# A change to a kernel

A Trainium2 kernel in raw Bass. Each change is traced through the code before it is run; then its result is given, and at the end why.

## The inputs

From the reference program:

~~~python
kernel_name = 'mk_lm_tower_d1_tok_ids256_r4_b7be50'
~~~

The reference program's inputs, by name, type and shape:

~~~text
x: int32 [2, 2048]
L0_tok_ple_table: float32 [32000, 512]
L0_attn_ln_g: float32 [64]
L0_attn_ln_b: float32 [64]
L0_attn_in_w: float32 [256, 64]
L0_attn_conv_w: float32 [128, 4]
L0_attn_conv_b: float32 [128]
L0_attn_out_w: float32 [64, 256]
L0_attn_f_in_w: float32 [256, 128]
L0_attn_f_conv_w: float32 [128, 4]
L0_attn_f_conv_b: float32 [128]
L0_attn_f_xproj_w: float32 [40, 128]
L0_attn_f_dt_w: float32 [128, 8]
L0_attn_f_dt_b: float32 [128]
L0_attn_f_Alog: float32 [128, 16]
L0_attn_f_D: float32 [128]
L0_attn_f_out_w: float32 [128, 128]
L0_attn_b_in_w: float32 [256, 128]
L0_attn_b_conv_w: float32 [128, 4]
L0_attn_b_conv_b: float32 [128]
L0_attn_b_xproj_w: float32 [40, 128]
L0_attn_b_dt_w: float32 [128, 8]
L0_attn_b_dt_b: float32 [128]
L0_attn_b_Alog: float32 [128, 16]
L0_attn_b_D: float32 [128]
L0_attn_b_out_w: float32 [128, 128]
L0_ffn_router_w: float32 [32, 64]
L0_ffn_router_b: float32 [32]
L0_ffn_W1: float32 [32, 64, 16]
L0_ffn_b1: float32 [32, 16]
L0_ffn_W2: float32 [32, 16, 64]
L0_ffn_b2: float32 [32, 64]
~~~

## The kernel

This version passes the check below. Parts that the changes do not touch are left out, as marked.

~~~python
from contextlib import ExitStack
import numpy as np
import concourse.bass as bass
from concourse import mybir
from concourse.alu_op_type import AluOpType as ALU
ACT = mybir.ActivationFunctionType
F32 = mybir.dt.float32
BF16 = mybir.dt.bfloat16
I32 = mybir.dt.int32
AX = mybir.AxisListType.X
P = 128
T = 512
NQ = 4
NR = 4
BIG = float(2.0 ** 120)
EPS = 1e-5
REV = slice(None, None, -1)
class Chain:
    def __init__(self, eng, sem):
        self.eng, self.sem, self.base, self.k = eng, sem, 0, 0
    def mark(self, ins):
        ins.then_inc(self.sem, 1)
        self.k += 1
    def wait(self):
        self.eng.wait_ge(self.sem, self.base + self.k)
    def step(self, ins):
        self.mark(ins)
        self.wait()
    def loop(self, start, end, body, per):
        base, k0 = self.base, self.k
        with self.eng.Fori(start, end) as i:
            self.base, self.k = base + k0 + (i - start) * per, 0
            body(i)
            assert self.k == per, self.k
        self.base, self.k = base, k0 + (end - start) * per
def build(nc, ins, out):
    x, table = ins["x"], ins["L0_tok_ple_table"]
    B, L = x.shape
    V, HID = table.shape
    DM = ins["L0_attn_ln_g"].shape[0]
    DH = ins["L0_attn_conv_w"].shape[0]
    NS = ins["L0_attn_f_Alog"].shape[1]
    R = ins["L0_attn_f_dt_w"].shape[1]
    E, _, H = ins["L0_ffn_W1"].shape
    SLICE = 3
    NTOK = B * L
    TILES = NTOK // P
    TB = TILES // B
    TC = T // P
    NCH = NTOK // T
    CB = L // T
    NBLK = E * H // P
    UNITS = 2 * NCH
    ARENA = 88 * 256
    DIRS = ("f", "b")
    assert DH == P and NQ * 32 == DH and NR * 4 == NS and 2 * DM == P
    with ExitStack() as ctx:
        def sb(name, shape, dt=F32):
            return ctx.enter_context(nc.sbuf_tensor(name, shape, dt))
        sems = {}
        def sem(name):
            if name not in sems:
                sems[name] = ctx.enter_context(nc.semaphore(name))
            return sems[name]
        ps = ctx.enter_context(nc.psum_tensor("ps", [P, 8, T], F32))
        bc_dram = nc.dram_tensor("bc_dram", (2, 2 * NS, NTOK), F32, kind="Internal").ap()
# ... lines 67 to 69 left out
        wT = sb("wT", [P, 16, P])
        gate_wT = sb("gate_wT", [DM, P])
        router_wT = sb("router_wT", [DM + 1, E])
# ... lines 73 to 81 left out
        w1 = sb("w1", [DM, E, H])
        b1 = sb("b1", [P, NBLK])
        w2 = sb("w2", [P, NBLK, DM])
        b2 = sb("b2", [E, DM])
        pick = sb("pick", [E + 1, NBLK, P], BF16)
        rank = sb("rank", [P, E])
# ... lines 88 to 90 left out
        gate = sb("gate", [P, NTOK])
        PADW = L + 3
# ... lines 93 to 97 left out
        ohTb = sb("ohTb", [E + 1, T], BF16)
        arena = sb("arena", [P, ARENA])
        def carve(of, at, *shape, rows=P):
            n = int(np.prod(shape))
            v = of[0:rows, at:at + n]
            if len(shape) > 1:
                names = "abcd"[:len(shape)]
                v = v.rearrange(f"p ({' '.join(names)}) -> p {' '.join(names)}",
                                **{k: s for k, s in zip(names, shape)})
            return v, at + n
# ... lines 108 to 137 left out
        hc, a = carve(arena, a, 2, NR, T)
        rep, a = carve(arena, a, B, 2, NR, T)
        assert a <= ARENA
        EXTRA = 2 * T + 4 * TC * DM
        extra = sb("extra", [P, EXTRA])
        bc_sb, _ = carve(extra, 0, 2, T, rows=2 * NS)
        ga, a = carve(extra, 0, 2, T)
        h1, a = carve(extra, a, TC, DM)
        sq3, a = carve(extra, a, TC, DM)
        lg, a = carve(extra, a, TC, E)
        oh, a = carve(extra, a, TC, E)
        mx, a = carve(extra, a, TC)
        mx2, a = carve(extra, a, TC)
        assert a <= EXTRA
        xs0 = xs[:, 0].rearrange("p d w -> p (d w)")
        hid, a = carve(xs0, 0, NBLK, T)
        xfT, a = carve(xs0, a, T, rows=DM + 1)
        ohT, a = carve(xs0, a, T, rows=E)
        h1b, a = carve(xs0, a, TC, DM)
        xc3, a = carve(xs0, a, TC, DM)
        xf, a = carve(xs0, a, TC, DM)
        fin, a = carve(xs0, a, TC, DM)
        assert a <= 2 * PADW
        def conv_wT(d, k):
            return wT[:, 2 + 4 * d + k, :]
        def flat(ap):
            return ap.rearrange("p a b -> p (a b)")
        A = lambda n: ins["L0_attn_" + n]
        loads = []
        def load(dst, src):
            loads.append((dst, src))
# ... lines 169 to 187 left out
        F = lambda n: ins["L0_ffn_" + n]
# ... lines 189 to 195 left out
        NLN = 2 * B
        UPD = NCH
        PAIR = 2 * NQ * NR
        def bank(b, tile):
            return 3 + (NQ * NR * b + tile) % 3
        def bank_age(b, tile):
            at = NQ * NR * b + tile
            return next(n for n in range(1, PAIR) if (at - n) % PAIR % 3 == at % 3)
        SIDE, SIDE2 = 2, 7
        def xs_at(d, i, b, shift=0):
            return xs[:, d, b, bass.ds((i - CB * d) * T + shift, T)]
        def z_at(d, i, b):
            return z[:, d, bass.ds((i - CB * d) * T + b * L, T)]
        def follows(d, i, b):
            if b == 0:
                return d, i, 1
            return (1 if isinstance(i, int) and i == CB - 1 else d), i + 1, 0
        def is_unit(i, b, *units):
            return isinstance(i, int) and 2 * i + b in units
        def a2_items(i, b):
            u = 2 * i + b
            if isinstance(i, int) and i == CB - 1:
                return [(u + UPD, 1, i + CB, b)]
            return [(u * 2 + 2, 0, i + 1, b), (u * 2 + 3, 1, i + CB, b)]
        def a2_before(i, b):
            if is_unit(i, b, 0):
                return None
            pi, pb = (i, 0) if b else (i - 1, 1)
            m = (pi * 2 + pb) + UPD if isinstance(pi, int) and pi == CB - 1 else (pi * 2 + pb) * 2 + 3
            return m, 1, pi + CB, pb
        def c_chunk(i, b, lag):
            bb = (b + lag) % 2
            j = i - CB - (lag - b + 1) // 2
            m = j * 2 + bb
            return None if isinstance(m, int) and not 0 <= m < NCH else (m, j, bb)
        def tokens(j, bb):
            return j * -1 + (CB * bb + CB - 1)
        def wait(eng, name, value):
            if not (isinstance(value, int) and value <= 0):
                eng.wait_ge(sem(name), value)
# ... lines 236 to 246 left out
            def body(i):
                unit(1, i, 1)
                unit(1, i + 1, 0)
# ... lines 250 to 261 left out
            def store_bc(item, d, i, b):
                k = b if isinstance(i, int) and i == 0 else d
                to = bc_dram[d, :, bass.ds(i * T + (b * L - CB * d * T), T)]
                sp.wait_ge(sem("bc_in_sbuf"), item + 1)
                sp.dma_start(to, bc_sb[:, k, :]) \
                  .then_inc(sem(f"bc_in_dram_{k}"), 16)
# ... lines 268 to 280 left out
            def store(m, j, bb):
                to = out.rearrange("b (t p) d -> p (b t) d", p=P)[:, bass.ds(tokens(j, bb) * TC, TC), :]
                sp.wait_ge(sem("fin_ready"), m + 2)
                sp.dma_start(to, fin) \
                  .then_inc(sem("out_done"), 16)
# ... lines 286 to 289 left out
            def unit(d, i, b):
                if not is_unit(i, b, 0, UNITS - 1):
                    load_rep(*follows(d, i, b))
                if d == 0 or is_unit(i, b, UPD):
                    if a2_before(i, b):
                        store_bc(*a2_before(i, b))
                if d == 0 and not (isinstance(i, int) and i == CB - 1):
                    store_bc(*a2_items(i, b)[0])
                if d and c_chunk(i, b, 3):
                    store(*c_chunk(i, b, 3))
# ... lines 300 to 302 left out
            sp.wait_ge(sem("out_done"), 16 * (NCH + 1))
# ... lines 304 to 306 left out
            def fill_where(view, pattern, base, fill):
                ch.step(pool.affine_select(out=view, in_=view, compare_op=ALU.not_equal, fill=fill,
                                           base=base, pattern=pattern, channel_multiplier=1))
# ... lines 310 to 329 left out
            def softplus(unit, b):
                pool.wait_ge(sem("sp_c"), unit + 1)
                pool.tensor_tensor(l_, l_, e_, ALU.subtract).then_inc(sem("sp_log1p"), 1)
                pool.wait_ge(sem("sp_log1p"), unit + 1)
                pool.tensor_tensor(dt[:, b], v_, l_, ALU.add).then_inc(sem("dt_ready"), 1)
            def by_c(i, b, q):
                done = (2 * i + b) * NQ + q
                if q == 0:
                    pool.wait_ge(sem(f"rep_in_{b}"), i * 64 + 64)
                if not (is_unit(i, b, 0) and q < 2):
                    pool.wait_ge(sem("summed"), done - 1)
                pool.wait_ge(sem("scans"), done * NR + NR)
                pool.tensor_tensor(flat(hc[:, q % 2]), flat(hs[:, q % 2]), flat(rep[:, b, 1]), ALU.mult) \
                    .then_inc(sem("hc_ready"), 1)
            def unit(d, i, b):
                for q in range(NQ):
                    by_c(i, b, q)
                    if q == 0 and not is_unit(i, b, UNITS - 1):
                        softplus(2 * i + b + 1, 1 - b)
# ... lines 349 to 351 left out
        def _(pe):
# ... lines 353 to 357 left out
            def turn(slot, src, at=0):
                k, m = src.shape[0], src.shape[1]
                return pe.transpose(ps[0:m, slot // 4, (slot % 4) * P + at:(slot % 4) * P + at + k],
                                    src, ident[0:k, 0:k])
# ... lines 362 to 383 left out
                def turn_chunk(c):
                    n = CB * b + c
                    if n >= 2:
                        pe.wait_ge(sem("uT_act"), n - 1)
                        pe.wait_ge(sem("uT_dve"), n - 1)
                    for t in range(TC):
                        tr = pe.transpose(ps[:, c % 2, t * P:t * P + P], flat(u2d[:, TB * b + TC * c + t]), ident[:])
                    tr.then_inc(sem("turned"), 1)
# ... lines 392 to 408 left out
            def a2_conv(m, d, i, b):
                wait(pe, "bc_in_sbuf", m)
                for k in range(4):
                    mm = pe.matmul(ps[:, SIDE, :], conv_wT(d, k), xs_at(d, i, b, k),
                                   start=(k == 0), stop=(k == 3))
                mm.then_inc(sem("xs_ps"), 1)
            def a2_z(m, d, i, b, free):
                wait(pe, *free)
                pe.matmul(ps[:, SIDE2, :], wT[:, 10 + d, :], xs_at(d, i, b, 3),
                          start=True, stop=True).then_inc(sem("z_ps"), 1)
            def a2_bc(m, d, i, b):
                pe.wait_ge(sem("xs_ready"), m + 1)
                pe.matmul(ps[:, SIDE, :], wT[:, 15, :],
                          xs_at(d, i, b), start=True, stop=True).then_inc(sem("bc_ps"), 1)
            for b in range(B):
                stage_a1(b)
            pe.wait_ge(sem("act_ready"), NCH)
            pe.wait_ge(sem("act_r_ready"), NCH)
            pe.wait_ge(sem("gate_ready"), NCH)
            for b in range(B):
                a2_conv(b, 0, 0, b)
                a2_z(b, 0, 0, b, ("z_ready", b))
                a2_bc(b, 0, 0, b)
            def pre(d, i, b, free):
                wait(pe, *free)
                pe.matmul(ps[:, SIDE2, :], dtproj[:, d, :], xs_at(d, i, b), start=True, stop=True) \
                  .then_inc(sem("pre_ps"), 1)
            def spread_group(i, b, q):
                done = (2 * i + b) * NQ + q
                if q == 0:
                    pe.wait_ge(sem("du_ready"), 2 * i + b + 1)
                wait(pe, "dbu_ready", done)
                pe.matmul(ps[:, 1, :], spread[:, q, :], du[:, b], start=True, stop=True) \
                  .then_inc(sem("du_spread"), 1)
                if q == 0:
                    pe.wait_ge(sem("dt_ready"), 2 * i + b + 1)
                wait(pe, "decay_ready", done * NR)
                pe.matmul(ps[:, 0, :], spread[:, q, :], dt[:, b], start=True, stop=True) \
                  .then_inc(sem("dt_spread"), 1)
            def nsum(d, i, b, q):
                if q == 0:
                    wait(pe, "yz_ready", 2 * i + b)
                    pe.matmul(ps[:, 6, :], skip[:, d, :], xs_at(d, i, b),
                              start=True, stop=False, skip_group_check=True)
                pe.wait_ge(sem("hc_ready"), (2 * i + b) * NQ + q + 1)
                for r in range(NR):
                    mm = pe.matmul(ps[32 * q:32 * q + 32, 6, :], fold[:], hc[:, q % 2, r],
                                   start=False, stop=(r == NR - 1), skip_group_check=True)
                mm.then_inc(sem("summed"), 1)
            def c_front(s, m, j, bb):
                if s == 3:
                    wait(pe, "softplus_a", m + UPD + 3 if not isinstance(m, int) else min(m + UPD + 3, UNITS))
                    wait(pe, "logits_read", m)
                    pe.matmul(ps[:, SIDE2, :], wT[:, 12, :], z[:, 0, bass.ds(tokens(j, bb) * T, T)],
                              start=True, stop=True).then_inc(sem("dir_out"), 1)
                if s == 4:
                    pe.wait_ge(sem("gated"), m * 2 + 1)
                    pe.wait_ge(sem("yz_ready"), m + UPD + 1)
                    pe.matmul(ps[:, SIDE2, :], wT[:, 13, :], z[:, 1, bass.ds(j * T + bb * L, T)],
                              start=True, stop=True).then_inc(sem("dir_out"), 1)
                if s == 5:
                    pe.wait_ge(sem("gated"), m * 2 + 2)
                    for t in range(TC):
                        for d in range(2):
                            mm = pe.matmul(ps[:, SIDE2, t * DM:t * DM + DM], ga[:, d, t * P:t * P + P],
                                           wT[:, 14, DM * d:DM * d + DM], start=(d == 0), stop=(d == 1))
                    mm.then_inc(sem("attn_ps"), 1)
            def c_middle(s, m, j, bb):
                if s == 1:
                    if isinstance(m, int) and m >= NCH - 3:
                        pe.wait_ge(sem("h1_sum"), m + 1)
                    else:
                        pe.wait_ge(sem("softplus_a"), m + UPD + 4)
                    pe.wait_ge(sem("xf_ready"), m + 1)
                    for h in range(TC // 2):
                        tr = pe.transpose(ps[:, SIDE2, h * P:h * P + P], flat(xf[:, 2 * h:2 * h + 2]), ident[:])
                    tr.then_inc(sem("xfT_ps"), 1)
                if s == 2:
                    pe.wait_ge(sem("xfT_ready"), m * 2 + 2)
                    for t in range(TC):
                        mm = pe.matmul(ps[:, SIDE2, t * E:t * E + E], xfT[:, t * P:t * P + P], router_wT[:],
                                       start=True, stop=True)
                    mm.then_inc(sem("logits_ps"), 1)
                if s == 3:
                    pe.wait_ge(sem("choice_ready"), m + 1)
                    pe.wait_ge(sem("fin_ready"), m + 1)
                    for t in range(TC):
                        tr = pe.transpose(ps[0:E, SIDE, t * P:t * P + P], oh[:, t], ident[:])
                    tr.then_inc(sem("choice_ps"), 1)
                if s >= 4:
                    k = s - 4
                    if k == 0:
                        pe.wait_ge(sem("choiceT_bf16"), m + 1)
                    else:
                        pe.wait_ge(sem("hidden"), m * NBLK + k)
                    pe.matmul(ps[:, SIDE, :], pick[:, k, :], ohTb[:], start=True, stop=False)
                    pe.matmul(ps[:, SIDE, :], w1[:, 8 * k:8 * k + 8, :].rearrange("p e h -> p (e h)"),
                              xfT[0:DM, :], start=False, stop=True).then_inc(sem("hidden_ps"), 1)
            def c_end(s, m, j, bb):
                if s < 2:
                    if s == 0:
                        pe.wait_ge(sem("hidden"), m * NBLK + NBLK)
                    for t in range(2 * s, 2 * s + 2):
                        for k in range(NBLK):
                            pe.matmul(ps[:, SIDE, t * DM:t * DM + DM], hid[:, k, t * P:t * P + P], w2[:, k, :],
                                      start=(k == 0), stop=False)
                        mm = pe.matmul(ps[:, SIDE, t * DM:t * DM + DM], ohT[:, t * P:t * P + P], b2[:],
                                       start=False, stop=True)
                    if s == 1:
                        mm.then_inc(sem("moe_ps"), 1)
            def c_slot(i, b, s):
                for lag, step in ((3, c_end), (2, c_middle), (1, c_front)):
                    if c_chunk(i, b, lag):
                        step(s, *c_chunk(i, b, lag))
            def unit(d, i, b):
                nd, ni, nb = follows(d, i, b)
                for s in range(2 * NQ):
                    q = s // 2
                    if s % 2 == 0:
                        spread_group(i, b, q)
                    elif q >= 2:
                        nsum(d, i, b, q - 2)
                    elif b:
                        nsum(d, i, 0, q + 2)
                    elif not is_unit(i, b, 0):
                        nsum(0 if is_unit(i, b, UPD) else d, i - 1, 1, q + 2)
                    if s == 0 and not is_unit(i, b, UNITS - 1):
                        if d == 0:
                            items = a2_items(i, b)
                            pre(nd, ni, nb, ("z_ready", items[0][0]))
                        elif is_unit(i, b, UPD, UPD + 1):
                            pre(nd, ni, nb, ("z_ready", 2 * UPD))
                        else:
                            pre(nd, ni, nb, ("h1_sum", (i - CB) * 2 + b - 1))
                    if d == 0 or is_unit(i, b, UPD):
                        if s == 0 and a2_before(i, b):
                            a2_bc(*a2_before(i, b))
                    if d == 0:
                        items = a2_items(i, b)
                        read = ("softplus_a", 2 * i + b + 2)
                        if len(items) == 2:
                            if s == 1:
                                a2_conv(*items[0])
                                a2_z(*items[0], read)
                            if s == 4:
                                a2_bc(*items[0])
                        if s == 5:
                            a2_conv(*items[-1])
                            a2_z(*items[-1], ("z_ready", items[-1][0]) if len(items) == 2 else read)
                    else:
                        c_slot(i, b, s)
            pe.wait_ge(sem("z_ready"), B)
            pre(0, 0, 0, ("z_ready", B))
            units(pe, unit)
# ... lines 563 to 568 left out
        def _(act_e):
            def ln_squares(ordinal, xc, sq):
                act_e.wait_ge(sem("ln_centred"), ordinal)
                act_e.activation(sq, xc, ACT.Square).then_inc(sem("ln_squares"), 1)
            def ln_rsqrt(ordinal, width):
                act_e.wait_ge(sem("ln_sumsq"), ordinal)
                act_e.activation(lns[:, 2, 0:width], lns[:, 1, 0:width], ACT.Ln, scale=1.0 / DM,
                                 bias=eps[:, 0:1]).then_inc(sem("ln_log"), 1)
                act_e.wait_ge(sem("ln_log"), ordinal)
                act_e.activation(lns[:, 3, 0:width], lns[:, 2, 0:width], ACT.Exp, scale=-0.5) \
                     .then_inc(sem("ln_rsqrt"), 1)
            def exp_ln_tables():
                act_e.preload_act_table_set("natural_log_exp_and_others")
# ... lines 582 to 606 left out
            def a2_silus(m, d, i, b):
                act_e.wait_ge(sem("xs_ps"), m + 1)
                act_e.wait_ge(sem("z_ps"), m + 1)
                act_e.activation(xs_at(d, i, b), ps[:, SIDE, :], ACT.Silu,
                                 bias=conv_b[:, 1 + d:2 + d]).then_inc(sem("xs_ready"), 1)
                act_e.activation(z_at(d, i, b), ps[:, SIDE2, :], ACT.Silu) \
                     .then_inc(sem("z_ready"), 1)
            def layernorm(ordinal):
                ln_squares(ordinal, flat(xc), flat(sq))
                ln_rsqrt(ordinal, TB)
# ... lines 617 to 625 left out
            def softplus(d, i, b, first=False):
# ... lines 627 to 631 left out
                act_e.activation(w_, ps[:, SIDE2, :], ACT.Abs, bias=dt_b[:, d:d + 1]).then_inc(sem("softplus_a"), 1)
                act_e.wait_ge(sem("softplus_a"), unit + 1)
                act_e.activation(e_, w_, ACT.Exp, scale=-1.0).then_inc(sem("softplus_e"), 1)
                act_e.wait_ge(sem("softplus_e"), unit + 1)
                act_e.activation(w_, e_, ACT.Identity, bias=1.0).then_inc(sem("softplus_w"), 1)
                act_e.wait_ge(sem("softplus_w"), unit + 1)
                act_e.activation(l_, w_, ACT.Ln).then_inc(sem("softplus_l"), 1)
            def decays(d, i, b, q, half):
                done = (2 * i + b) * NQ + q
                if half == 0:
                    act_e.wait_ge(sem("dt_spread"), done + 1)
                for r in range(2 * half, 2 * half + 2):
                    tile = NR * q + r
                    if not (is_unit(i, b, 0) and tile < 3):
                        act_e.wait_ge(sem("scans"), done * NR + r + 1 - bank_age(b, tile))
                    act_e.activation(ps[:, bank(b, tile), :], ps[:, 0, :], ACT.Exp,
                                     scale=negA[:, d, q, r:r + 1]).then_inc(sem("decay_ready"), 1)
            def c_front(s, m, j, bb):
                if s == 5:
                    ln_squares(m + (NLN + 1), flat(xc3), flat(sq3))
                if s == 6:
                    ln_rsqrt(m + (NLN + 1), TC)
            def c_middle(s, m, j, bb):
                if s == 1:
                    act_e.wait_ge(sem("xfT_ps"), m + 1)
                    for h in range(2):
                        act_e.activation(
                            xfT[0:DM, :].rearrange("p (g h t) -> p g h t", h=2, t=P)[:, :, h],
                            ps[DM * h:DM * h + DM, SIDE2, 0:T // 2].rearrange("p (g t) -> p g t", t=P),
                            ACT.Copy).then_inc(sem("xfT_ready"), 1)
                if s == 3:
                    act_e.wait_ge(sem("choiceT"), m + 1)
                    act_e.activation(ohTb[0:E, :], ohT, ACT.Copy).then_inc(sem("choiceT_bf16"), 1)
                if s >= 4:
                    k = s - 4
                    act_e.wait_ge(sem("hidden_ps"), m * NBLK + k + 1)
                    act_e.activation(hid[:, k, :], ps[:, SIDE, :], ACT.Relu, bias=b1[:, k:k + 1]) \
                         .then_inc(sem("hidden"), 1)
            def c_slot(i, b, s):
                for lag, step in ((2, c_middle), (1, c_front)):
                    if c_chunk(i, b, lag):
                        step(s, *c_chunk(i, b, lag))
            def unit(d, i, b):
                for s in range(2 * NQ):
                    decays(d, i, b, s // 2, s % 2)
                    if s == 1 and not is_unit(i, b, UNITS - 1):
                        softplus(*follows(d, i, b))
                    if d == 0:
                        items = a2_items(i, b)
                        if s == 3 and len(items) == 2:
                            a2_silus(*items[0])
                            exp_ln_tables()
                        if s == 7:
                            a2_silus(*items[-1])
                            exp_ln_tables()
                    else:
                        c_slot(i, b, s)
# ... lines 689 to 694 left out
        def _(dve):
# ... lines 696 to 739 left out
            def small(k, width):
                return lns[:, k, 0:width]
            def ln_centre(src, xc, width):
                ch.step(dve.tensor_reduce(small(0, width), src, AX, ALU.add))
                ch.step(dve.tensor_scalar(small(0, width), small(0, width), 1.0 / DM, None, ALU.mult))
                dve.tensor_tensor(xc, src, small(0, width).unsqueeze(2).broadcast_to([P, width, DM]),
                                  ALU.subtract).then_inc(sem("ln_centred"), 1)
            def ln_var(ordinal, sq, width):
                dve.wait_ge(sem("ln_squares"), ordinal)
                dve.tensor_reduce(small(1, width), sq, AX, ALU.add).then_inc(sem("ln_sumsq"), 1)
                dve.wait_ge(sem("ln_sumsq"), ordinal)
                ch.mark(dve.tensor_scalar(small(4, width), small(1, width), 1.0 / DM, EPS, ALU.mult, ALU.add))
            def ln_scale(ordinal, xc, width, outs):
                dve.wait_ge(sem("ln_rsqrt"), ordinal)
                r, t, y = small(3, width), small(5, width), small(6, width)
                ch.step(dve.tensor_tensor(t, r, r, ALU.mult))
                ch.step(dve.tensor_tensor(t, t, small(4, width), ALU.mult))
                ch.step(dve.tensor_scalar(t, t, -0.5, 1.5, ALU.mult, ALU.add))
                ch.step(dve.tensor_tensor(y, t, r, ALU.mult))
                wide = y.unsqueeze(2).broadcast_to([P, width, DM])
                for o in outs[:-1]:
                    ch.mark(dve.tensor_tensor(o, xc, wide, ALU.mult))
                return dve.tensor_tensor(outs[-1], xc, wide, ALU.mult)
            LN_STEPS = 7
# ... lines 764 to 781 left out
            def softplus_c(unit):
                dve.wait_ge(sem("softplus_l"), unit + 1)
                dve.scalar_tensor_tensor(e_, w_, -1.0, e_, ALU.add, ALU.subtract).then_inc(sem("sp_c"), 1)
            def dt_times_u(d, i, b):
                dve.wait_ge(sem("dt_ready"), 2 * i + b + 1)
                dve.tensor_tensor(du[:, b], dt[:, b], xs_at(d, i, b), ALU.mult).then_inc(sem("du_ready"), 1)
            def keep_last(g, d, b, q):
                dve.wait_ge(sem("scans"), g * NR + NR)
                dve.tensor_copy(carry[:, d, b, q], hs[:, q % 2, :, T - 1]).then_inc(sem("carried"), 1)
            def group_input(d, i, b, q):
                g = (2 * i + b) * NQ + q
                if q:
                    keep_last(g - 1, d, b, q - 1)
                elif not is_unit(i, b, 0):
                    keep_last(g - 1, 0 if is_unit(i, b, UPD) else d, 1 - b, NQ - 1)
                dve.wait_ge(sem("du_spread"), g + 1)
                if q == 0:
                    dve.wait_ge(sem(f"rep_in_{b}"), i * 64 + 64)
                dve.tensor_tensor(dbu, ps[:, 1, :].unsqueeze(1).broadcast_to([P, NR, T]), rep[:, b, 0],
                                  ALU.mult).then_inc(sem("dbu_ready"), 1)
            def group_scans(d, i, b, q):
                g = (2 * i + b) * NQ + q
                if not (isinstance(i, int) and i in (0, CB)):
                    dve.wait_ge(sem("carried"), g - 2 * NQ + 1)
                if not (is_unit(i, b, 0) and q < 2):
                    dve.wait_ge(sem("hc_ready"), g - 1)
                dve.wait_ge(sem("dbu_ready"), g + 1)
                for r in range(NR):
                    dve.wait_ge(sem("decay_ready"), g * NR + r + 1)
                    dve.tensor_tensor_scan(hs[:, q % 2, r], ps[:, bank(b, NR * q + r), :], dbu[:, r],
                                           carry[:, d, b, q, r:r + 1], ALU.mult, ALU.add) \
                       .then_inc(sem("scans"), 1)
            def y_by_z(d, i, b):
                unit = 2 * i + b
                dve.wait_ge(sem("summed"), unit * NQ + NQ)
                zc = z_at(d, i, b)
                dve.tensor_tensor(zc, ps[:, 6, :], zc, ALU.mult).then_inc(sem("yz_ready"), 1)
            def bc_out(m, d, i, b):
                k = b if isinstance(i, int) and i == 0 else d
                dve.wait_ge(sem("bc_ps"), m + 1)
                if not (isinstance(m, int) and m < 2):
                    before = i * 2 + b - 1 if d == 0 else (i - CB) * 2 + b + 1
                    dve.wait_ge(sem(f"bc_in_dram_{k}"), before * 16)
                dve.tensor_copy(bc_sb[:, k, :], ps[2 * NS * d:2 * NS * d + 2 * NS, SIDE, :]) \
                   .then_inc(sem("bc_in_sbuf"), 1)
            def c_front(s, m, j, bb):
                if s in (3, 4):
                    d = s - 3
                    dve.wait_ge(sem("dir_out"), m * 2 + d + 1)
                    if isinstance(m, int) and m == 0:
                        dve.wait_ge(sem(f"bc_in_dram_{d}"), 16 * (NCH - 1 + 2 * d))
                    elif d == 0:
                        dve.wait_ge(sem("attn_ps"), m)
                    dve.tensor_tensor(ga[:, d], ps[:, SIDE2, :] if d == 0 else ps[:, SIDE2, REV],
                                      gate[:, bass.ds(tokens(j, bb) * T, T)], ALU.mult).then_inc(sem("gated"), 1)
                if s == 5:
                    dve.wait_ge(sem("attn_ps"), m + 1)
                    dve.tensor_tensor(flat(h1), ps[:, SIDE2, 0:TC * DM], flat(x0[:, bass.ds(tokens(j, bb) * TC, TC), :]),
                                      ALU.add).then_inc(sem("h1_sum"), 1)
                    dve.wait_ge(sem("h1_sum"), m + 1)
                    ln_centre(h1, xc3, TC)
                if s == 6:
                    ln_var(m + (NLN + 1), sq3, TC)
                if s == 7:
                    ln_scale(m + (NLN + 1), xc3, TC, [xf]).then_inc(sem("xf_ready"), 1)
            def c_middle(s, m, j, bb):
                if s == 2:
                    dve.wait_ge(sem("logits_ps"), m + 1)
                    dve.tensor_copy(flat(lg), ps[:, SIDE2, 0:TC * E]).then_inc(sem("logits_read"), 1)
                    dve.wait_ge(sem("logits_read"), m + 1)
                    ch.step(dve.tensor_reduce(mx, lg, AX, ALU.max))
                    ch.step(dve.tensor_tensor(lg, lg, mx.unsqueeze(2).broadcast_to([P, TC, E]), ALU.is_equal))
                    ch.step(dve.tensor_tensor(lg, lg, rank[:].unsqueeze(1).broadcast_to([P, TC, E]), ALU.mult))
                    ch.step(dve.tensor_reduce(mx2, lg, AX, ALU.max))
                    dve.tensor_tensor(oh, lg, mx2.unsqueeze(2).broadcast_to([P, TC, E]), ALU.is_equal) \
                       .then_inc(sem("choice_ready"), 1)
                    ch.mark(dve.tensor_copy(h1b, h1))
                if s == 3:
                    dve.wait_ge(sem("choice_ps"), m + 1)
                    dve.tensor_copy(ohT, ps[0:E, SIDE, :]).then_inc(sem("choiceT"), 1)
            C_MARKS = LN_STEPS + 5
            def c_end(s, m, j, bb):
                if s == 1:
                    dve.wait_ge(sem("moe_ps"), m + 1)
                    dve.wait_ge(sem("out_done"), m * 16 + 16)
                    dve.scalar_tensor_tensor(flat(fin), ps[:, SIDE, 0:TC * DM], 0.0, flat(h1b),
                                             ALU.max, ALU.add).then_inc(sem("fin_ready"), 1)
            def c_slot(i, b, s):
                for lag, step in ((3, c_end), (2, c_middle), (1, c_front)):
                    if c_chunk(i, b, lag):
                        step(s, *c_chunk(i, b, lag))
            def unit(d, i, b):
                for s in range(2 * NQ):
                    q = s // 2
                    if s % 2 == 0:
                        group_input(d, i, b, q)
                    else:
                        group_scans(d, i, b, q)
                    if s == 3:
                        if b:
                            y_by_z(d, i, 0)
                        elif not is_unit(i, b, 0):
                            y_by_z(0 if is_unit(i, b, UPD) else d, i - 1, 1)
                        if not is_unit(i, b, UNITS - 1):
                            softplus_c(2 * i + b + 1)
                    if s == 5 and not is_unit(i, b, UNITS - 1):
                        dt_times_u(*follows(d, i, b))
                    if d == 0 or is_unit(i, b, UPD):
                        if s == 1 and a2_before(i, b):
                            bc_out(*a2_before(i, b))
                    if d == 0 and s == 4 and len(a2_items(i, b)) == 2:
                        bc_out(*a2_items(i, b)[0])
                    if d:
                        c_slot(i, b, s)
                if is_unit(i, b, UPD - 1):
                    dve.wait_ge(sem("summed"), NQ * UPD - 2)
                    ch.step(dve.memset(xfT[DM:DM + 1, :], 1.0))
                    dve.memset(fin, 0.0).then_inc(sem("out_done"), 16)
                    dve.wait_ge(sem("out_done"), 16)
                    dve.memset(ohTb[E:E + 1, :], 1.0).then_inc(sem("fin_ready"), 1)
            def loop(start, end, body):
                ch.loop(start, end, body, 2 * C_MARKS)
# ... lines 904 to 912 left out
_INS = ["x", "L0_tok_ple_table"] + ["L0_attn_" + n for n in (
# ... lines 914 to 917 left out
def kernel(**inputs):
# ... lines 919 to 922 left out
    for name in _INS:
        a = np.ascontiguousarray(inputs[name])
        arrays[f"in_{name}"] = a
        aps[name] = nc.dram_tensor(f"in_{name}", a.shape, mybir.dt.from_np(a.dtype), kind="ExternalInput").ap()
    B, L = inputs["x"].shape
    out = nc.dram_tensor("out_h", (B, L, inputs["L0_attn_ln_g"].shape[0]), F32, kind="ExternalOutput").ap()
# ... lines 929 to 932 left out
~~~

## The check

Each version is built for the chip and then run in the instruction-level simulator with its race detector on. The run must end, and the outputs must be finite and agree with the reference within bounds. A version can fail by a data race, a semaphore race, a deadlock, NaN or inf, wrong values, a read of memory that it has not written, or a refusal by the build. The simulator fills memory that was never written with NaN and refuses most reads of bytes that still belong to an earlier tile. The race detector takes semaphore waits and drains, with what follows from them, as order. Queue order serves between TensorE's matmuls and transposes, except in the row-tile case below; on another engine it does not order a compute instruction's write after an earlier compute instruction's read, whatever the distance. It also counts as data races, when nothing orders them, two engines on one PSUM bank and 32-partition quadrant, reads included; two matmuls from different row tiles of one tiling mode into one bank and quadrant; and two Pool instructions in which different Q7 cores both read or both write the same 16 partitions, the cores being counted from each operand's start partition. A wait on an engine's compute instruction covers its earlier compute instructions. Most reads of SBUF or PSUM bytes last written under another tensor's name are refused, padding included.

## Change 1, to the kernel above

~~~diff
--- before.py
+++ after.py
@@ -138,25 +138,26 @@
         hc, a = carve(arena, a, 2, NR, T)
         rep, a = carve(arena, a, B, 2, NR, T)
         assert a <= ARENA
-        EXTRA = 2 * T + 4 * TC * DM
+        EXTRA = 2 * T + 6 * TC * DM
         extra = sb("extra", [P, EXTRA])
         bc_sb, _ = carve(extra, 0, 2, T, rows=2 * NS)
         ga, a = carve(extra, 0, 2, T)
         h1, a = carve(extra, a, TC, DM)
+        xf, a = carve(extra, a, TC, DM)
+        fin, a = carve(extra, a, TC, DM)
         sq3, a = carve(extra, a, TC, DM)
         lg, a = carve(extra, a, TC, E)
+        eq, a = carve(extra, a, TC, E)
         oh, a = carve(extra, a, TC, E)
         mx, a = carve(extra, a, TC)
         mx2, a = carve(extra, a, TC)
         assert a <= EXTRA
         xs0 = xs[:, 0].rearrange("p d w -> p (d w)")
         hid, a = carve(xs0, 0, NBLK, T)
-        xfT, a = carve(xs0, a, T, rows=DM + 1)
+        xfT, a = carve(xs0, a, B, T, rows=DM + 1)
         ohT, a = carve(xs0, a, T, rows=E)
         h1b, a = carve(xs0, a, TC, DM)
         xc3, a = carve(xs0, a, TC, DM)
-        xf, a = carve(xs0, a, TC, DM)
-        fin, a = carve(xs0, a, TC, DM)
         assert a <= 2 * PADW
         def conv_wT(d, k):
             return wT[:, 2 + 4 * d + k, :]
@@ -433,13 +434,15 @@
                 wait(pe, *free)
                 pe.matmul(ps[:, SIDE2, :], dtproj[:, d, :], xs_at(d, i, b), start=True, stop=True) \
                   .then_inc(sem("pre_ps"), 1)
-            def spread_group(i, b, q):
+            def spread_du(i, b, q):
                 done = (2 * i + b) * NQ + q
                 if q == 0:
                     pe.wait_ge(sem("du_ready"), 2 * i + b + 1)
                 wait(pe, "dbu_ready", done)
                 pe.matmul(ps[:, 1, :], spread[:, q, :], du[:, b], start=True, stop=True) \
                   .then_inc(sem("du_spread"), 1)
+            def spread_dt(i, b, q):
+                done = (2 * i + b) * NQ + q
                 if q == 0:
                     pe.wait_ge(sem("dt_ready"), 2 * i + b + 1)
                 wait(pe, "decay_ready", done * NR)
@@ -456,17 +459,15 @@
                                    start=False, stop=(r == NR - 1), skip_group_check=True)
                 mm.then_inc(sem("summed"), 1)
             def c_front(s, m, j, bb):
-                if s == 3:
-                    wait(pe, "softplus_a", m + UPD + 3 if not isinstance(m, int) else min(m + UPD + 3, UNITS))
+                if s == 5:
+                    wait(pe, "fin_ready", m - 1)
+                    pe.matmul(ps[:, SIDE, :], wT[:, 12, :], z[:, 0, bass.ds(tokens(j, bb) * T, T)],
+                              start=True, stop=True).then_inc(sem("dir_out"), 1)
                     wait(pe, "logits_read", m)
-                    pe.matmul(ps[:, SIDE2, :], wT[:, 12, :], z[:, 0, bass.ds(tokens(j, bb) * T, T)],
-                              start=True, stop=True).then_inc(sem("dir_out"), 1)
-                if s == 4:
-                    pe.wait_ge(sem("gated"), m * 2 + 1)
                     pe.wait_ge(sem("yz_ready"), m + UPD + 1)
                     pe.matmul(ps[:, SIDE2, :], wT[:, 13, :], z[:, 1, bass.ds(j * T + bb * L, T)],
                               start=True, stop=True).then_inc(sem("dir_out"), 1)
-                if s == 5:
+                if s == 7:
                     pe.wait_ge(sem("gated"), m * 2 + 2)
                     for t in range(TC):
                         for d in range(2):
@@ -474,87 +475,84 @@
                                            wT[:, 14, DM * d:DM * d + DM], start=(d == 0), stop=(d == 1))
                     mm.then_inc(sem("attn_ps"), 1)
             def c_middle(s, m, j, bb):
-                if s == 1:
-                    if isinstance(m, int) and m >= NCH - 3:
-                        pe.wait_ge(sem("h1_sum"), m + 1)
-                    else:
-                        pe.wait_ge(sem("softplus_a"), m + UPD + 4)
+                if s == 3:
+                    pe.wait_ge(sem("softplus_a"), m + UPD + 4 if not isinstance(m, int) else min(m + UPD + 4, UNITS))
                     pe.wait_ge(sem("xf_ready"), m + 1)
                     for h in range(TC // 2):
                         tr = pe.transpose(ps[:, SIDE2, h * P:h * P + P], flat(xf[:, 2 * h:2 * h + 2]), ident[:])
                     tr.then_inc(sem("xfT_ps"), 1)
-                if s == 2:
+                if s == 4:
                     pe.wait_ge(sem("xfT_ready"), m * 2 + 2)
                     for t in range(TC):
-                        mm = pe.matmul(ps[:, SIDE2, t * E:t * E + E], xfT[:, t * P:t * P + P], router_wT[:],
+                        mm = pe.matmul(ps[:, SIDE2, t * E:t * E + E], xfT[:, bb, t * P:t * P + P], router_wT[:],
                                        start=True, stop=True)
                     mm.then_inc(sem("logits_ps"), 1)
-                if s == 3:
+                if s == 7:
                     pe.wait_ge(sem("choice_ready"), m + 1)
-                    pe.wait_ge(sem("fin_ready"), m + 1)
+                    pe.wait_ge(sem("gated"), m * 2 + 3 if not (isinstance(m, int) and m == NCH - 1) else m * 2 + 2)
                     for t in range(TC):
                         tr = pe.transpose(ps[0:E, SIDE, t * P:t * P + P], oh[:, t], ident[:])
                     tr.then_inc(sem("choice_ps"), 1)
-                if s >= 4:
-                    k = s - 4
-                    if k == 0:
+            def c_end(s, m, j, bb):
+                if s < NBLK:
+                    if s == 0:
+                        pe.wait_ge(sem("choiceT"), m + 1)
                         pe.wait_ge(sem("choiceT_bf16"), m + 1)
                     else:
-                        pe.wait_ge(sem("hidden"), m * NBLK + k)
-                    pe.matmul(ps[:, SIDE, :], pick[:, k, :], ohTb[:], start=True, stop=False)
-                    pe.matmul(ps[:, SIDE, :], w1[:, 8 * k:8 * k + 8, :].rearrange("p e h -> p (e h)"),
-                              xfT[0:DM, :], start=False, stop=True).then_inc(sem("hidden_ps"), 1)
-            def c_end(s, m, j, bb):
-                if s < 2:
-                    if s == 0:
-                        pe.wait_ge(sem("hidden"), m * NBLK + NBLK)
-                    for t in range(2 * s, 2 * s + 2):
+                        pe.wait_ge(sem("hidden"), m * NBLK + s)
+                    pe.matmul(ps[:, SIDE, :], pick[:, s, :], ohTb[:], start=True, stop=False)
+                    pe.matmul(ps[:, SIDE, :], w1[:, 8 * s:8 * s + 8, :].rearrange("p e h -> p (e h)"),
+                              xfT[0:DM, bb, :], start=False, stop=True).then_inc(sem("hidden_ps"), 1)
+                if s == NBLK:
+                    pe.wait_ge(sem("hidden"), m * NBLK + NBLK)
+                    for t in range(TC):
                         for k in range(NBLK):
                             pe.matmul(ps[:, SIDE, t * DM:t * DM + DM], hid[:, k, t * P:t * P + P], w2[:, k, :],
                                       start=(k == 0), stop=False)
                         mm = pe.matmul(ps[:, SIDE, t * DM:t * DM + DM], ohT[:, t * P:t * P + P], b2[:],
                                        start=False, stop=True)
-                    if s == 1:
-                        mm.then_inc(sem("moe_ps"), 1)
+                    mm.then_inc(sem("moe_ps"), 1)
             def c_slot(i, b, s):
                 for lag, step in ((3, c_end), (2, c_middle), (1, c_front)):
                     if c_chunk(i, b, lag):
                         step(s, *c_chunk(i, b, lag))
             def unit(d, i, b):
-                nd, ni, nb = follows(d, i, b)
                 for s in range(2 * NQ):
                     q = s // 2
                     if s % 2 == 0:
-                        spread_group(i, b, q)
-                    elif q >= 2:
-                        nsum(d, i, b, q - 2)
-                    elif b:
-                        nsum(d, i, 0, q + 2)
-                    elif not is_unit(i, b, 0):
-                        nsum(0 if is_unit(i, b, UPD) else d, i - 1, 1, q + 2)
-                    if s == 0 and not is_unit(i, b, UNITS - 1):
+                        spread_du(i, b, q)
+                    else:
+                        spread_dt(i, b, q)
+                        if q >= 2:
+                            nsum(d, i, b, q - 2)
+                        elif b:
+                            nsum(d, i, 0, q + 2)
+                        elif not is_unit(i, b, 0):
+                            nsum(0 if is_unit(i, b, UPD) else d, i - 1, 1, q + 2)
+                    if s == 1 and not is_unit(i, b, UNITS - 1):
                         if d == 0:
-                            items = a2_items(i, b)
-                            pre(nd, ni, nb, ("z_ready", items[0][0]))
+                            free = ("z_ready", a2_items(i, b)[0][0])
                         elif is_unit(i, b, UPD, UPD + 1):
-                            pre(nd, ni, nb, ("z_ready", 2 * UPD))
+                            free = ("z_ready", 2 * UPD)
                         else:
-                            pre(nd, ni, nb, ("h1_sum", (i - CB) * 2 + b - 1))
-                    if d == 0 or is_unit(i, b, UPD):
-                        if s == 0 and a2_before(i, b):
-                            a2_bc(*a2_before(i, b))
+                            free = ("h1_sum", (i - CB) * 2 + b - 1)
+                        pre(*follows(d, i, b), free)
+                    if s == 1 and (d == 0 or is_unit(i, b, UPD)) and a2_before(i, b):
+                        a2_bc(*a2_before(i, b))
                     if d == 0:
                         items = a2_items(i, b)
                         read = ("softplus_a", 2 * i + b + 2)
                         if len(items) == 2:
-                            if s == 1:
+                            if s == 2:
+                                a2_z(*items[0], read)
+                            if s == 3:
                                 a2_conv(*items[0])
-                                a2_z(*items[0], read)
-                            if s == 4:
+                            if s == 5:
                                 a2_bc(*items[0])
-                        if s == 5:
+                        if s == 6:
+                            a2_z(*items[-1], ("z_ready", items[-1][0]) if len(items) == 2 else read)
+                        if s == 7:
                             a2_conv(*items[-1])
-                            a2_z(*items[-1], ("z_ready", items[-1][0]) if len(items) == 2 else read)
                     else:
                         c_slot(i, b, s)
             pe.wait_ge(sem("z_ready"), B)
@@ -646,29 +644,31 @@
                         act_e.wait_ge(sem("scans"), done * NR + r + 1 - bank_age(b, tile))
                     act_e.activation(ps[:, bank(b, tile), :], ps[:, 0, :], ACT.Exp,
                                      scale=negA[:, d, q, r:r + 1]).then_inc(sem("decay_ready"), 1)
-            def c_front(s, m, j, bb):
-                if s == 5:
-                    ln_squares(m + (NLN + 1), flat(xc3), flat(sq3))
-                if s == 6:
+            def c_middle(s, m, j, bb):
+                if s == 0:
                     ln_rsqrt(m + (NLN + 1), TC)
-            def c_middle(s, m, j, bb):
-                if s == 1:
+                if s == 3:
                     act_e.wait_ge(sem("xfT_ps"), m + 1)
                     for h in range(2):
                         act_e.activation(
-                            xfT[0:DM, :].rearrange("p (g h t) -> p g h t", h=2, t=P)[:, :, h],
+                            xfT[0:DM, bb, :].rearrange("p (g h t) -> p g h t", h=2, t=P)[:, :, h],
                             ps[DM * h:DM * h + DM, SIDE2, 0:T // 2].rearrange("p (g t) -> p g t", t=P),
                             ACT.Copy).then_inc(sem("xfT_ready"), 1)
-                if s == 3:
-                    act_e.wait_ge(sem("choiceT"), m + 1)
-                    act_e.activation(ohTb[0:E, :], ohT, ACT.Copy).then_inc(sem("choiceT_bf16"), 1)
-                if s >= 4:
-                    k = s - 4
-                    act_e.wait_ge(sem("hidden_ps"), m * NBLK + k + 1)
-                    act_e.activation(hid[:, k, :], ps[:, SIDE, :], ACT.Relu, bias=b1[:, k:k + 1]) \
+                if s == 4:
+                    act_e.wait_ge(sem("logits_ps"), m + 1)
+                    wait(act_e, "choice_ready", m)
+                    act_e.activation(flat(lg), ps[:, SIDE2, 0:TC * E], ACT.Copy).then_inc(sem("logits_read"), 1)
+                if s == 7:
+                    act_e.wait_ge(sem("choice_ps"), m + 1)
+                    act_e.activation(ohT, ps[0:E, SIDE, :], ACT.Copy).then_inc(sem("choiceT"), 1)
+                    act_e.activation(ohTb[0:E, :], ps[0:E, SIDE, :], ACT.Copy).then_inc(sem("choiceT_bf16"), 1)
+            def c_end(s, m, j, bb):
+                if s < NBLK:
+                    act_e.wait_ge(sem("hidden_ps"), m * NBLK + s + 1)
+                    act_e.activation(hid[:, s, :], ps[:, SIDE, :], ACT.Relu, bias=b1[:, s:s + 1]) \
                          .then_inc(sem("hidden"), 1)
             def c_slot(i, b, s):
-                for lag, step in ((2, c_middle), (1, c_front)):
+                for lag, step in ((3, c_end), (2, c_middle)):
                     if c_chunk(i, b, lag):
                         step(s, *c_chunk(i, b, lag))
             def unit(d, i, b):
@@ -825,43 +825,40 @@
                 dve.tensor_copy(bc_sb[:, k, :], ps[2 * NS * d:2 * NS * d + 2 * NS, SIDE, :]) \
                    .then_inc(sem("bc_in_sbuf"), 1)
             def c_front(s, m, j, bb):
-                if s in (3, 4):
-                    d = s - 3
-                    dve.wait_ge(sem("dir_out"), m * 2 + d + 1)
-                    if isinstance(m, int) and m == 0:
-                        dve.wait_ge(sem(f"bc_in_dram_{d}"), 16 * (NCH - 1 + 2 * d))
-                    elif d == 0:
-                        dve.wait_ge(sem("attn_ps"), m)
-                    dve.tensor_tensor(ga[:, d], ps[:, SIDE2, :] if d == 0 else ps[:, SIDE2, REV],
-                                      gate[:, bass.ds(tokens(j, bb) * T, T)], ALU.mult).then_inc(sem("gated"), 1)
                 if s == 5:
+                    for d in range(2):
+                        dve.wait_ge(sem("dir_out"), m * 2 + d + 1)
+                        if isinstance(m, int) and m == 0:
+                            dve.wait_ge(sem(f"bc_in_dram_{d}"), 16 * (NCH - 1 + 2 * d))
+                        elif d == 0:
+                            dve.wait_ge(sem("attn_ps"), m)
+                        dve.tensor_tensor(ga[:, d], ps[:, SIDE, :] if d == 0 else ps[:, SIDE2, REV],
+                                          gate[:, bass.ds(tokens(j, bb) * T, T)], ALU.mult) \
+                           .then_inc(sem("gated"), 1)
+                if s == 7:
                     dve.wait_ge(sem("attn_ps"), m + 1)
                     dve.tensor_tensor(flat(h1), ps[:, SIDE2, 0:TC * DM], flat(x0[:, bass.ds(tokens(j, bb) * TC, TC), :]),
                                       ALU.add).then_inc(sem("h1_sum"), 1)
                     dve.wait_ge(sem("h1_sum"), m + 1)
                     ln_centre(h1, xc3, TC)
-                if s == 6:
+                    dve.wait_ge(sem("ln_centred"), m + (NLN + 1))
+                    dve.tensor_tensor(flat(sq3), flat(xc3), flat(xc3), ALU.mult).then_inc(sem("ln_squares"), 1)
                     ln_var(m + (NLN + 1), sq3, TC)
-                if s == 7:
+            def c_middle(s, m, j, bb):
+                if s == 1:
                     ln_scale(m + (NLN + 1), xc3, TC, [xf]).then_inc(sem("xf_ready"), 1)
-            def c_middle(s, m, j, bb):
-                if s == 2:
-                    dve.wait_ge(sem("logits_ps"), m + 1)
-                    dve.tensor_copy(flat(lg), ps[:, SIDE2, 0:TC * E]).then_inc(sem("logits_read"), 1)
+                if s == 5:
                     dve.wait_ge(sem("logits_read"), m + 1)
                     ch.step(dve.tensor_reduce(mx, lg, AX, ALU.max))
-                    ch.step(dve.tensor_tensor(lg, lg, mx.unsqueeze(2).broadcast_to([P, TC, E]), ALU.is_equal))
-                    ch.step(dve.tensor_tensor(lg, lg, rank[:].unsqueeze(1).broadcast_to([P, TC, E]), ALU.mult))
-                    ch.step(dve.tensor_reduce(mx2, lg, AX, ALU.max))
-                    dve.tensor_tensor(oh, lg, mx2.unsqueeze(2).broadcast_to([P, TC, E]), ALU.is_equal) \
+                    ch.step(dve.tensor_tensor(eq, lg, mx.unsqueeze(2).broadcast_to([P, TC, E]), ALU.is_equal))
+                    ch.step(dve.tensor_tensor(eq, eq, rank[:].unsqueeze(1).broadcast_to([P, TC, E]), ALU.mult))
+                    ch.step(dve.tensor_reduce(mx2, eq, AX, ALU.max))
+                    dve.tensor_tensor(oh, eq, mx2.unsqueeze(2).broadcast_to([P, TC, E]), ALU.is_equal) \
                        .then_inc(sem("choice_ready"), 1)
                     ch.mark(dve.tensor_copy(h1b, h1))
-                if s == 3:
-                    dve.wait_ge(sem("choice_ps"), m + 1)
-                    dve.tensor_copy(ohT, ps[0:E, SIDE, :]).then_inc(sem("choiceT"), 1)
             C_MARKS = LN_STEPS + 5
             def c_end(s, m, j, bb):
-                if s == 1:
+                if s == NBLK:
                     dve.wait_ge(sem("moe_ps"), m + 1)
                     dve.wait_ge(sem("out_done"), m * 16 + 16)
                     dve.scalar_tensor_tensor(flat(fin), ps[:, SIDE, 0:TC * DM], 0.0, flat(h1b),
@@ -887,15 +884,15 @@
                     if s == 5 and not is_unit(i, b, UNITS - 1):
                         dt_times_u(*follows(d, i, b))
                     if d == 0 or is_unit(i, b, UPD):
-                        if s == 1 and a2_before(i, b):
+                        if s == 2 and a2_before(i, b):
                             bc_out(*a2_before(i, b))
-                    if d == 0 and s == 4 and len(a2_items(i, b)) == 2:
+                    if d == 0 and s == 6 and len(a2_items(i, b)) == 2:
                         bc_out(*a2_items(i, b)[0])
                     if d:
                         c_slot(i, b, s)
                 if is_unit(i, b, UPD - 1):
                     dve.wait_ge(sem("summed"), NQ * UPD - 2)
-                    ch.step(dve.memset(xfT[DM:DM + 1, :], 1.0))
+                    ch.step(dve.memset(xfT[DM:DM + 1], 1.0))
                     dve.memset(fin, 0.0).then_inc(sem("out_done"), 16)
                     dve.wait_ge(sem("out_done"), 16)
                     dve.memset(ohTb[E:E + 1, :], 1.0).then_inc(sem("fin_ready"), 1)
~~~

### Trace

1. Hunks in order.
 - Carving: `EXTRA` grows to 2T + 6·TC·DM. `xf` and `fin` move from `xs0` to `extra`, `eq` is new, and `xfT` gains a B axis.
 - PE: `spread_group` splits into `spread_du` and `spread_dt`.
 - PE `c_front`: the direction matmuls move to s=5, the first into bank `SIDE`(2), the second into `SIDE2`(7). The attention output goes to s=7.
 - PE `c_middle`: slots 3, 4, 7. `c_end`: hidden blocks at s=0..3, moe at s=4.
 - PE `unit`: `pre` and `a2_bc` at s=1, with a2 work at s=2, 3, 5, 6, 7.
 - ACT: loses `ln_squares` for chunks, takes the logits copy and the `ohT` choice copy, and the hidden Relus move to lag 3.
 - DVE: slots move, squares are made on DVE, `eq` is used, fin is at s=4, `bc_out` at s=2 and s=6, and the memset covers both `xfT` halves.

2. Sizes. `w1[:, 8*k:8*k+8]` forming 128 columns over 4 blocks gives E=32, H=16, NBLK=4. With DM=64 and TC=4, `extra` uses 1024 + 4·256 + 3·128 + 8 = 2440 of 2560 floats. `xs0` uses 2048 + 1024 + 512 + 256 + 256 = 4096, the same total as before. Both asserts hold.

3. `xs0` lifetime: does the wider `xfT` memset hit live forward `xs`? It writes partition 64, flat columns 2048..3071, so the last three columns of b=0 and about the first 1021 of b=1. It runs after `dve.wait_ge(sem("summed"), NQ * UPD - 2)`, when the skip matmul of the last forward unit has completed and the earlier units with it. `fin` in `extra` begins past column 2T, so it misses `bc_sb`. No conflict.

4. Forward a2 order, unit u: can it deadlock?
 - PE s=1 issues `pre`, then `a2_bc` for item 2u+1; DVE s=2 `bc_out` takes it.
 - PE s=3 `a2_conv` (item 2u+2) waits `bc_in_sbuf` 2u+2, given by that copy. ACT s=3 silus follow.
 - PE s=5 `a2_bc` waits `xs_ready`; DVE s=6 copies; PE s=7 `a2_conv` of item 2u+3 waits for that copy.
 - PE s=6 `a2_z` waits `z_ready` 2u+3, raised at ACT s=3.
 Each wait points to an earlier slot, or to the same slot on an engine not waiting back. The remaining waits of `softplus` and `load_rep` are left out. No cycle appears in the printed lines.

5. `c_chunk` numbering. For unit u, lag 1 gives m = u−UPD−1, lag 2 gives u−UPD−2, lag 3 gives u−UPD−3. For b=1, lag 3: j=i−CB−1, bb=0, m=2(i−CB)−2, which agrees. So one unit holds `c_front` f, `c_middle` f−1, `c_end` f−2.

6. Bank `SIDE2` in the backward units.
 - `pre` at s=1 waits `h1_sum` f, the previous attention read.
 - The xf transpose at s=3 waits `softplus_a` m+UPD+4 = u+2, the softplus of the next unit.
 - The logits wait `xfT_ready`.
 - The second direction matmul waits `logits_read` f.
 - The attention matmul waits `gated` 2f+2.
 Each overwriter waits for the previous reader.

7. Bank `SIDE` in the same unit.
 - s=0 hidden waits `choiceT` and `choiceT_bf16`, covering both ACT reads.
 - s=1..3 wait `hidden`; s=4 moe waits `hidden` m·4+4.
 - s=4 on DVE: `scalar_tensor_tensor(flat(fin), ps[:, SIDE, 0:TC * DM], ...)` reads the moe result and increments `fin_ready`.
 - s=5 on PE: `wait(pe, "fin_ready", m - 1)`, then `pe.matmul(ps[:, SIDE, :], wT[:, 12, :], ...)`.
 Does that wait cover the fin read?

8. Counting `fin_ready`: the `ohTb` memset makes it 1, and `c_end` of chunk e makes it e+2; the store's `sp.wait_ge(sem("fin_ready"), m + 2)` confirms this. In the unit of front f, the reader is chunk e=f−2, which makes it f. PE waits only for f−1, reached by chunk f−3.
 First case, unit UPD+3: f=2, e=0. PE waits for 1, already met by the memset, while the read of chunk 0 raises it to 2. Middle trip, f=5: the wait is 4, met by chunk 2, while chunk 3's read gives 5. The wait is one short on every trip from f=2.

9. Is there another path from the fin read to that matmul? PE's waits after the moe matmuls and before it:
 - `spread_dt` at s=5, q=2: `decay_ready` (4u+2)·4, the decays of group 1. These come from ACT slots 2 and 3, which wait on scans no later than DVE s=3.
 - `nsum(d, i, b, 0)`: `yz_ready` u, raised by DVE at s=3, and `hc_ready` 4u+1, the Pool product of group 0, after the scans of DVE s=1.
 - At s=4 `c_middle`: `xfT_ready`, from ACT s=3.
 DVE's fin is in s=4, after all of these, and itself waits `moe_ps`. `logits_read` and the unit's next `yz_ready` wait are issued after the `SIDE` matmul, and `yz_ready` m+UPD+1 = u is again the s=3 value. Nothing orders the DVE read before the TensorE write. Both touch bank 2 on all quadrants and the same columns 0..255. The Trainium skill's PSUM page says the hardware does not arbitrate such an overlap and raises a collision, so order must come from a semaphore.

10. The other overwriter of `SIDE`, the choice transposes at s=7, waits `gated` 2m+3, the read of the first direction. On the last chunk it waits 2m+2 with no front, but `choice_ready` comes from DVE s=5, after fin at s=4, so that one is covered.

11. New SBUF reads and overwrites.
 - `lg`: ACT waits `choice_ready` m, after DVE's reads of it.
 - `eq` is written and read with `ch.step` between.
 - `h1b`: fin reads it at s=4; the copy at s=5 follows several `ch.step` waits.
 - `h1`: the copy's read precedes the `gated` instructions, which the attention matmul waits for, and DVE waits `attn_ps` before the new write.
 - `xfT[:, bb]`: rewritten two chunks later, after `xfT_ps`, a later PE instruction than its hidden reads.
 - `ohT`, `ohTb`: rewritten after `choice_ps`, which PE raises after the moe matmuls.
 - `oh`: rewritten after `logits_read`, downstream of a later PE instruction than the transposes.
 `C_MARKS` stays 7+5.

12. Operands: ACT copies PSUM to SBUF and GpSimd gets no PSUM operand, so no refusal shows. The body of `units` is left out, but chunk pairs f and f−2 occur in any case.

13. Weighing: the forward units show no fault. The unordered pair on bank 2 exists on every schedule from unit UPD+3 onward, and any wrong value would only be its consequence. The forecast is a data race: the DVE moe read against the TensorE direction matmul, the wait being one count too small.

Verdict before the run: it fails with a data race (chance of passing: 5 in 100).

### Result

The version failed with a data race.

~~~text
PsumBankConflict: PSUM bank conflict (core 0): PE WRITE(ps) and the earlier DVE READ(ps) both use PSUM bank 2, partitions 0-31, and nothing orders them: the earlier instruction is DVE instruction #456 and engine PE is only synchronized with DVE instructions through #452.
Prior Instruction I-4839 : DVE TensorScalarPtr wait:S[out_done]>=R[DVE_tmp_4836] out=[dt.float32@extra_set+1536:[[2560, 128], [1, 256]]] in=[dt.float32@ps_set+1024:[[4096, 128], [1, 256]], 0, dt.float32@xs_set+3584:[[8204, 128], [1, 256]]] op0=AluOpType.max reverse0=False op1=AluOpType.add reverse1=False apply_transpose=False is_tensor_scalar_addr=False is_scalar_tensor_tensor=True is_tensor_tensor_scan=False negate_second_output=False  update:S[fin_ready]++1
Current Instruction I-1879 :  PE Matmult out=[dt.float32@ps_set+1024:[[4096, 128], [1, 512]]] in=[dt.float32@z_set:R[PE_tmp_1877][[8192, 128], [1, 512]], dt.float32@wT_set+1536:[[2048, 128], [1, 128]]] start_tensor_calc=True stop_tensor_calc=True tile_size=(128, 128) tile_position=(0, 0)  update:S[dir_out]++1
~~~

## Trying a fix

Steps 8 and 9 found it: DVE #456, updating `fin_ready`, is unordered with PE's bank-2 matmul; synchronization reaches #452. The wait needs count `m`. Likewise, moving `choiceT` to ACT leaves the last chunk's `h1b` copy likely unordered before `fin`; `ch.step` supplies that wait.

~~~diff
--- before.py
+++ after.py
@@ -461,5 +461,5 @@
             def c_front(s, m, j, bb):
                 if s == 5:
-                    wait(pe, "fin_ready", m - 1)
+                    wait(pe, "fin_ready", m)
                     pe.matmul(ps[:, SIDE, :], wT[:, 12, :], z[:, 0, bass.ds(tokens(j, bb) * T, T)],
                               start=True, stop=True).then_inc(sem("dir_out"), 1)
@@ -856,5 +856,5 @@
                     dve.tensor_tensor(oh, eq, mx2.unsqueeze(2).broadcast_to([P, TC, E]), ALU.is_equal) \
                        .then_inc(sem("choice_ready"), 1)
-                    ch.mark(dve.tensor_copy(h1b, h1))
+                    ch.step(dve.tensor_copy(h1b, h1))
             C_MARKS = LN_STEPS + 5
             def c_end(s, m, j, bb):
~~~

Front `m` meets chunk m-2, whose moe read raises `fin_ready` to `m`, so the wait now covers it. That read sits in DVE slot 4 and needs only PE's slot-4 result and an earlier store, so no cycle appears. `ch.step` marks once like `ch.mark`, so `C_MARKS` stays. The left-out tail remains the main risk: another order that only the old slots supplied may be missing there. Chance of passing: 80 in 100.

The patched version passed the check.

The run confirms the patched version as a whole (not run on a chip); the `h1b` hunk was not tested alone, and its cause rests on the left-out tail. The `fin_ready` hunk cures the reported race, giving up overlap of the read and the matmul. `ch.step` also makes DVE wait on chunks that a later step covered. The forecast's "needs only PE's slot-4 result and an earlier store" is false for chunk 0: the `fin` memset supplies its `out_done`.

## Why change 1 failed

The deciding rule is in the check: two engines on one PSUM bank and quadrant need an order, here the count that the bank's last reader in the same unit raises. Before the change this matmul wrote `SIDE2` after `logits_read`, and the next writer of `SIDE`, the choice transposes, waited `fin_ready` m+1. The Trainium skill's PSUM page adds that a colliding reader mostly gets wrong data. A run on the chip could therefore give wrong values if the two overlap (not run).

The trace in hindsight. Steps 8 and 9 decided it; the result settles them.

Step 11 is true that "the copy at s=5 follows several `ch.step` waits", which orders the copy after the earlier `fin` read, but it leaves out the next `fin` read after the copy. Those steps come before the `h1b` copy, which is only `ch.mark`ed. For other chunks the next front's `ch.step` covers it. For chunk NCH-1 no front follows, and the printed lines show no wait on the copy before `fin` reads `h1b`. Earlier, DVE's `choiceT` copy lay on the path to `moe_ps`; moving it to ACT removed that. This is a likely second race, which no run showed; the patched version makes DVE wait for the copy at once.

Step 4 rested partly on left-out lines.

To carry over. When a PSUM write moves to another bank, find the last access to that bank and quadrant by each other engine before it, in whichever unit that lies, and require a wait that covers it: either for the value that access raises, counted from the initial increment, or for one that follows from it. When a copy moves to another engine, check every chunk, the last included, for the orders that its increment used to carry.
